# A change to a kernel

A Trainium2 kernel in Tile. Each change is traced through the code before it is run; then its result is given, and at the end why.

## The inputs

From the reference program:

~~~python
kernel_name = 'mk_macaron_d2_jaxref_r4_6ea76e'
~~~

The reference program's inputs, by name, type and shape:

~~~text
L0_attn_x: float32 [8, 1024, 256]
L0_attn_w_qkv: float32 [256, 768]
L0_attn_w_out: float32 [256, 256]
L0_attn_b_out: float32 [256]
L0_ffn_Wr: float32 [256, 8]
L0_ffn_br: float32 [8]
L0_ffn_W_up: float32 [4, 256, 682]
L0_ffn_b_up: float32 [4, 682]
L0_ffn_W_down: float32 [8, 682, 256]
L0_ffn_b_down: float32 [8, 256]
L1_attn_ln_gamma: float32 [256]
L1_attn_ln_beta: float32 [256]
L1_attn_in_proj_w: float32 [1024, 256]
L1_attn_conv_w: float32 [512, 1, 4]
L1_attn_conv_b: float32 [512]
L1_attn_x_proj_w: float32 [96, 512]
L1_attn_dt_proj_w: float32 [512, 64]
L1_attn_dt_proj_b: float32 [512]
L1_attn_A_log: float32 [512, 16]
L1_attn_D: float32 [512]
L1_attn_out_proj_w: float32 [256, 512]
L1_ffn_W_r: float32 [256, 256]
L1_ffn_W_k: float32 [256, 256]
L1_ffn_W_v: float32 [256, 256]
L1_ffn_mu_r: float32 [256]
L1_ffn_mu_k: float32 [256]
~~~

## The kernel

This version passes the check below. Parts that the changes do not touch are left out, as marked.

~~~python
from contextlib import ExitStack
import concourse.bass as bass
import concourse.tile as tile
from concourse import mybir
from concourse.masks import make_identity
from concourse._compat import with_exitstack
F32 = mybir.dt.float32
BF16 = mybir.dt.bfloat16
I32 = mybir.dt.int32
AF = mybir.ActivationFunctionType
ALU = mybir.AluOpType
AX = mybir.AxisListType
# ... lines 13 to 15 left out
D = 256
# ... lines 17 to 21 left out
NF = len(FCH)
# ... lines 23 to 34 left out
class Net:
    def __init__(self, ctx, tc, B, T):
# ... lines 37 to 44 left out
        cp = ctx.enter_context(tc.tile_pool(name="consts", bufs=1))
# ... lines 46 to 83 left out
class Moe:
# ... lines 85 to 87 left out
    def __init__(self, cp, net, Wr, br, W_up, b_up, W_down, b_down):
# ... lines 89 to 101 left out
        self.same = cp.tile([P, self.SC, E], F32, name="same")
        nc.vector.tensor_copy(self.same, one.unsqueeze(1).to_broadcast([P, self.SC, E]))
        self.same = self.same.rearrange("p c e -> p (c e)")
        self.before = cp.tile([P, P], F32, name="before")
        nc.gpsimd.affine_select(
            self.before, self.same, [[1, P]], ALU.is_gt, 0.0, base=0, channel_multiplier=-1
# ... lines 108 to 134 left out
    def steps_front(self, pool, ps, x, b, rows, S, tag, big=None):
        net, nc = self.net, self.net.nc
        NT, T = net.NT, net.T
# ... lines 138 to 185 left out
    def choose(self, S, lo, hi, pool, two, ps):
# ... lines 187 to 224 left out
        nc.vector.tensor_scalar(gt, ST, tf, 0.0, ALU.is_gt, ALU.add, accum_out=ngt)
        eq = pool.tile([P, W], F32, name="eq")
        neq = pool.tile([P, 1], F32, name="neq")
        nc.vector.tensor_scalar(eq, ST, tf, 0.0, ALU.is_equal, ALU.add, accum_out=neq)
        pg = counts(ngt, self.same)
        need = pool.tile([P, 1], F32, name="need")
        nc.vector.tensor_scalar(need, pg, -1.0, float(K), ALU.mult, ALU.add)
        pq = counts(neq, self.before)
# ... lines 233 to 243 left out
        pb = counts(nsel, self.before)
# ... lines 245 to 252 left out
        for t, op, by in ((lo, ALU.bitwise_and, P - 1), (hi, ALU.arith_shift_right, 7)):
# ... lines 254 to 295 left out
    def room(self, st):
        st = st.enter_context
        return (
            st(self.net.tc.tile_pool(name="ch", bufs=1, side="right")),
            st(self.net.tc.tile_pool(name="ch2", bufs=2, side="right")),
# ... lines 301 to 304 left out
    def run(self, S, rows, acc):
# ... lines 306 to 309 left out
        with ExitStack() as st:
# ... lines 311 to 315 left out
            for i in range(2):
                wu = wp.tile([P, KC, NF * P], F32, name=f"wu{i}")
                nc.gpsimd.memset(wu[:, :, F:], 0.0)
                wus.append(wu)
                bus.append(wp.tile([P, NF], F32, name=f"bu{i}"))
                wd = wp.tile([P, NF, D], F32, name=f"wd{i}")
                nc.gpsimd.memset(wd[:, NF - 1, :], 0.0)
                wds.append(wd)
# ... lines 324 to 326 left out
                mids.append(mid)
                wh = wp.tile([P, net.C, 32], BF16, name=f"wh{i}")
                nc.gpsimd.memset(wh, 0.0)
                whs.append(wh)
# ... lines 331 to 368 left out
            def gather(e):
                toks[e] = []
                for j in range(KT):
# ... lines 372 to 376 left out
                    toks[e].append(tk)
# ... lines 378 to 436 left out
class Attention:
    W = 512
    PAIR = 2
    def __init__(self, net, pool, w_qkv, w_out, b_out):
        self.net, nc = net, net.nc
        T, W = net.T, self.W
# ... lines 443 to 469 left out
        for i in range(2):
# ... lines 471 to 473 left out
            self.va.append(v)
# ... lines 475 to 532 left out
        net, nc, pools = self.net, self.net.nc, self.pools
# ... lines 534 to 586 left out
    def steps_qk(self, q, p):
        net, nc, pools = self.net, self.net.nc, self.pools
        T, W = net.T, self.W
        c0 = p * P
        for name in ("q", "k"):
            q.side[name, p] = pools["side"].tile([P, T], F32, name=f"side_{name}")
        for t0 in range(0, T, W):
            for i, name in enumerate(("q", "k")):
# ... lines 595 to 601 left out
                self.pipe.filled(lambda t=q.side[name, p], t0=t0, pq=pq: nc.scalar.copy(
# ... lines 603 to 606 left out
        for name in ("q", "k"):
            nc.sync.dma_start(
                self.padded[name, p % 2].rearrange("g h s t -> (g h) s t")[:, 0:HD, :],
                q.side[name, p],
# ... lines 611 to 669 left out
        nc, W, pools = self.net.nc, self.W, self.pools
# ... lines 671 to 710 left out
        for t0 in range(0, w, W):
# ... lines 712 to 737 left out
    def steps_front(self, moe, x, b, rows, S):
        net, nc, pools = self.net, self.net.nc, self.pools
        NT, T = net.NT, net.T
# ... lines 741 to 793 left out
    class Sequence:
        def __init__(self, b):
            self.b, self.side = b, {}
    class Lists:
        def __init__(self):
            self.lists = []
        def add(self, steps, first=False):
            entry = [next(steps, None), steps]
            self.lists.insert(0 if first else len(self.lists), entry)
            return entry
        def step(self, entry):
            kind = entry[0]
            entry[0] = next(entry[1], None)
            if entry[0] is None:
                self.lists.remove(entry)
# ... lines 809 to 816 left out
    def run(self, pools, load, store):
        net = self.net
        self.pools, self.pipe, work = pools, self.Pipe(), self.Lists()
# ... lines 820 to 827 left out
        for t in range(len(groups) + 1):
# ... lines 829 to 836 left out
            for u in range(U):
                if now:
                    i, k0, k1 = self.rows[u]
                if old:
                    a, j = self.cols[u]
                    q0 = max(a, j * P)
                    pT = pools["pT"].tile([P, HG, self.W], F32, name="pT")
                for part, (ha, hb) in enumerate((((0, 1), (2, 3)), ((2, 3), (0, 1)))):
                    na, nb = ("s1", "s1", "s2", "s2"), ("s2", "s2", "s1", "s1")
                    if not (now and old):
                        ha = hb = range(HG) if part == 0 else ()
                    sa, sb = {}, {}
                    if now:
                        sa = self.logits(
                            na, lambda r: (qT[r, i * P : (i + 1) * P], kT[r, k0:k1]), ha
                        )
                    if old:
                        sb = self.logits(
                            nb, lambda r: (okT[r, j * P : (j + 1) * P], oqT[r, q0 : a + self.W]),
                            hb,
                        )
                    self.pipe.flush()
                    if now:
                        self.maxima(self.rows[u], t, sa)
                    if old:
                        self.weights(self.cols[u], sb, pT)
                    if part == 0:
                        while len(behind) > LAG - bool(old):
                            self.sums(*behind.pop(0))
                        if not now:
                            work.take("pe")
                        work.take("")
                        continue
                    if old:
                        self.causal(self.cols[u], pT)
                        behind.append((self.cols[u], *old, pT))
                    if u == 0 and old:
                        self.less_max(t - 1, 1)
                    elif u == 4 and now:
                        self.less_max(t, 0)
                    else:
                        work.take("pe")
                    work.take("")
                if u == 2 and now:
                    if g == 1:
                        work.drain(qk)
                    if g < NG - 1:
                        self.place(q, g + 1)
                    if g == 0:
                        qk = work.add(self.steps_qk(q, 1), first=True)
                    if g == 2 and nxt:
                        ins = work.add(
                            self.steps_in(nxt, lambda x, b=nxt.b: load(x, b)), first=True
                        )
                if u == 3 and old and old[1] == 0 and old[0].b:
                    work.drain(outs)
                    outs = work.add(self.steps_end(seqs[old[0].b - 1], 0, store))
                if u == 7 and not now:
                    half = work.add(self.steps_out(old[0], 0, self.W))
            if now and g == NG - 1:
                work.drain(ins)
        while behind:
            self.sums(*behind.pop(0))
        work.drain(outs)
        work.drain(half)
        outs = work.add(self.steps_end(seqs[-1], self.W, store))
        work.drain(outs)
        self.pipe.flush()
class need:
    def __init__(self, hold=False, banks=False, when=None, gap=0, **us):
        self.us, self.hold, self.banks, self.when, self.gap = us, hold, banks, when, gap
        self.work = 0.2 + sum(us.values())
class Layer1:
    W = 512
    NP = 8
    G = P // NP
    PARTS = NS // NP
    Q = 4
    RG = 32
    AHEAD = 4
# ... lines 917 to 922 stand in the diff
            return t
        self.mixed = {}
        for n, w, mu in (("r", Wr_t, mu_r), ("k", Wk_t, mu_k)):
            m = column(f"cm_m{n}", mu, KC)
            w0 = pool.tile([P, KC, D], F32, name=f"cm_w{n}0")
            nc.sync.dma_start(w0, w.rearrange("(k p) d -> p k d", p=P))
            w1 = pool.tile([P, KC, D], F32, name=f"cm_w{n}1")
            n1 = pool.tile([P, KC], F32, name=f"cm_n{n}")
            nc.vector.tensor_scalar(n1, m, -1.0, 1.0, ALU.mult, ALU.add)
            for k in range(KC):
                nc.vector.tensor_scalar(w1[:, k, :], w0[:, k, :], n1[:, k : k + 1], None, ALU.mult)
                nc.vector.tensor_scalar(w0[:, k, :], w0[:, k, :], m[:, k : k + 1], None, ALU.mult)
            self.mixed[n] = (w1, w0)
        self.wv = pool.tile([P, KC, D], F32, name="cm_wv")
        nc.sync.dma_start(self.wv, Wv_t.rearrange("(k p) d -> p k d", p=P))
        self.gamma = column("ln_g", ln_gamma, KC)
        self.beta = column("ln_b", ln_beta, KC)
        self.conv_b = column("conv_b", conv_b, NDC)
        self.skip = column("skip", Dp, NDC)
        self.w_in = pool.tile([P, KC, 2 * DI], F32, name="w_in")
        nc.sync.dma_start(self.w_in, in_t.rearrange("(k p) e -> p k e", p=P))
        self.taps = pool.tile([P, NDC, TAPS], F32, name="taps")
        nc.sync.dma_start(self.taps, conv_w.rearrange("(c p) o k -> p c (o k)", p=P))
        self.w_x = pool.tile([P, NDC, RK + 2 * NS], F32, name="w_x")
        nc.sync.dma_start(self.w_x, xp_t.rearrange("(c p) e -> p c e", p=P))
        self.XR = RK + 2 * NS
        self.w_dt = pool.tile([self.XR + 1, DI], F32, name="w_dt")
        nc.gpsimd.memset(self.w_dt[RK : self.XR, :], 0.0)
        nc.sync.dma_start(self.w_dt[0:RK, :], dtp_t)
        nc.sync.dma_start(self.w_dt[self.XR : self.XR + 1, :], dtp_b.unsqueeze(0))
        self.w_out = pool.tile([P, NDC, D], F32, name="w_out")
        nc.sync.dma_start(self.w_out, out_t.rearrange("(c p) e -> p c e", p=P))
        n = DI // self.G
        self.A = pool.tile([P, self.PARTS, n], F32, name="A")
        with net.tc.tile_pool(name="l1_al", bufs=1) as once, net.tc.tile_pool(
            name="l1_a", bufs=1, space=PSUM
        ) as ps:
            al = once.tile([n, self.PARTS, P], F32, name="al")
            a0 = once.tile([n, self.G, NS], F32, name="al0")
            nc.sync.dma_start(a0, A_log.rearrange("(i d) n -> i d n", d=self.G))
            pa = ps.tile([P, self.PARTS, n], F32, name="pa")
            for i in range(self.PARTS):
                nc.vector.tensor_copy(
                    al[:, i, :].rearrange("i (d n) -> i d n", n=self.NP),
                    a0[:, :, i * self.NP : (i + 1) * self.NP],
                )
                nc.tensor.transpose(pa[:, i, :], al[:, i, :], net.ident[0:n, 0:n])
            nc.scalar.activation(self.A, pa, AF.Exp)
        nc.vector.tensor_scalar(self.A, self.A, -1.0, None, ALU.mult)
        one = pool.tile([P, self.G], F32, name="pick1")
        nc.vector.tensor_reduce(
            one, net.ident.rearrange("p (d n) -> p d n", n=self.NP), AX.X, ALU.add
        )
        self.pick = pool.tile([P, self.RG // self.G, self.RG], F32, name="pick")
        nc.gpsimd.memset(self.pick, 0.0)
        for j in range(self.RG // self.G):
            nc.gpsimd.tensor_copy(self.pick[:, j, j * self.G : (j + 1) * self.G], one)
        self.minus = pool.tile([P, 1], F32, name="minus")
        nc.gpsimd.memset(self.minus, -1.0)
    def tables(self):
        self.net.nc.scalar.preload_act_table_set("natural_log_exp_and_others")
    class Pipe:
        def __init__(self):
            self.take = None
        def flush(self):
            if self.take:
                take, self.take = self.take, None
                take()
        def filled(self, take):
            self.flush()
            self.take = take
    def bank(self, pools, shape, name):
        return pools["ps"].tile(shape, F32, name=name, tag="mm")
    def rsqrt(self, small, r, v):
        nc = self.net.nc
        yield need(act=0.6)
        nc.scalar.activation(r, v, AF.Ln)
        nc.scalar.activation(r, r, AF.Exp, scale=-0.5)
        yield need(pool=0.8)
        t = small.tile(list(v.shape), F32, name="newton")
        nc.gpsimd.tensor_tensor(t, r, r, ALU.mult)
        nc.gpsimd.tensor_tensor(t, t, v, ALU.mult)
        nc.gpsimd.tensor_scalar(t, t, -0.5, 1.5, ALU.mult, ALU.add)
        nc.gpsimd.tensor_tensor(r, r, t, ALU.mult)
# ... lines 1007 to 1019 stand in the diff
        self.net.nc.gpsimd.tensor_scalar(off, off, -1.0, None, ALU.mult)
        return off
    def stats(self, small, x, keep):
        nc, NT = self.net.nc, self.net.NT
        st = small.tile([P, NT, 6], F32, name="ln_st")
        mv = small.tile([P, NT, 2], F32, name="ln_mv")
        for c0 in range(0, NT, 2):
            yield need(dve=1.1)
            for c in range(c0, c0 + 2):
                nc.vector.bn_stats(st[:, c, :], x[:, c, :])
            for c in range(c0, c0 + 2):
                nc.vector.bn_aggr(mv[:, c, :], st[:, c, :])
        keep.append(mv)
    def turned(self, pools, pipe, x, scale, offset, put):
        net, nc = self.net, self.net.nc
        pt = last = None
        for c in range(net.NT + 1):
            yield need(pe=0.25, act=0.7, hold=c % 2 == 1)
            if c < net.NT:
                xn = pools["xn"].tile([P, D], F32, name="xn")
                nc.scalar.activation(
                    xn, x[:, c, :], AF.Identity, bias=offset[:, c : c + 1], scale=scale[:, c : c + 1]
                )
            if last is not None:
                if c % 2:
                    pt = self.bank(pools, [P, KC, 2 * P], "tr")
                o = (c - 1) % 2 * P
                for k in range(KC):
                    nc.tensor.transpose(pt[:, k, o : o + P], last[:, k * P : (k + 1) * P], net.ident)
                if c % 2 == 0:
                    pipe.filled(lambda t0=(c - 2) * P, pt=pt: put(t0, 2 * P, pt))
            last = xn
        yield need(act=0.7, banks=True)
        pipe.flush()
    def steps_mix(self, q, pools, pipe, x):
        net, nc = self.net, self.net.nc
        T, W, NT = net.T, self.W, net.NT
        small = pools["small"]
        keep = []
        yield from self.stats(small, x, keep)
        mv, = keep
        yield need(pool=0.3)
        ve = small.tile([P, NT], F32, name="cm_ve")
        nc.gpsimd.tensor_scalar(ve, mv[:, :, 1], 1e-5, None, ALU.add)
        rs = small.tile([P, NT], F32, name="cm_rs")
        yield from self.rsqrt(small, rs, ve)
        off = self.minus_mean(small, mv, rs, "cm_off")
        xT = pools["mixT"].tile([P, KC, 1 + T], F32, name="mixT")
        nc.gpsimd.memset(xT[:, :, 0:1], 0.0)
        yield from self.turned(
            pools, pipe, x, rs, off,
            lambda t0, w, p: nc.scalar.copy(xT[:, :, 1 + t0 : 1 + t0 + w], p),
        )
        for t0 in range(0, T, W):
            ka = []
            for m in range(KC):
                for k in range(KC):
                    yield need(pe=1.7, act=0.6, hold=k == 0)
                    if k == 0:
                        pk = self.bank(pools, [P, W], "pk")
                    for late, w in enumerate(self.mixed["k"]):
                        nc.tensor.matmul(
                            pk, w[:, k, m * P : (m + 1) * P],
                            xT[:, k, t0 + late : t0 + late + W],
                            start=(k + late == 0), stop=(k + late == KC),
                        )
                def squared(pk=pk):
                    a = pools["ka"].tile([P, W], F32, name="ka")
                    nc.scalar.activation(a, pk, AF.Relu)
                    nc.scalar.activation(a, a, AF.Square)
                    ka.append(a)
                pipe.filled(squared)
            got = []
            for i in range(0, W, 2 * P):
                for j in range(2):
                    yield need(pe=1.7, hold=True)
                    if j == 0:
                        pr = self.bank(pools, [P, 2, D], "pr")
                    for k in range(KC):
                        for late, w in enumerate(self.mixed["r"]):
# ... lines 1100 to 1104 left out
                got.append((i, pr))
                pipe.filled(None)
            gates = []
            for i, pr in got:
# ... lines 1109 to 1112 left out
                gates.append((i, r))
# ... lines 1114 to 1129 left out
        yield need(banks=True)
        pipe.flush()
    def steps_before(self, q, pools, pipe, load, keep_x):
        net, nc = self.net, self.net.nc
        T, W, NT = net.T, self.W, net.NT
# ... lines 1135 to 1138 left out
        yield need(gap=4)
# ... lines 1140 to 1145 left out
        yield need(pool=0.3)
# ... lines 1147 to 1158 left out
        yield need(pool=0.7)
# ... lines 1160 to 1171 left out
        for c in range(NDC):
# ... lines 1173 to 1188 left out
            pipe.flush()
            tap = pools["tap"].tile([P, TAPS, P], F32, name="tap")
            for k in range(TAPS):
                nc.scalar.mul(tap[:, k, :], net.ident, self.taps[:, c, k : k + 1])
            o = None
            for t0 in range(0, T, W):
                for k in range(TAPS):
                    if k % 2 == 0:
                        yield need(pe=1.7, act=0.3, hold=k == 0, when=q.room)
                    if o is None:
                        o = pools["uc"].tile([P, T], F32, name="uc")
                    if k == 0:
                        pc = self.bank(pools, [P, W], "pc")
                    nc.tensor.matmul(
                        pc, tap[:, k, :], u[:, k + t0 : k + t0 + W],
                        start=(k == 0), stop=(k == TAPS - 1),
                    )
                pipe.filled(lambda t0=t0, pc=pc: nc.scalar.activation(
                    o[:, t0 : t0 + W], pc, AF.Identity, bias=self.conv_b[:, c : c + 1]
                ))
            yield need(act=0.6, banks=True, gap=1)
            pipe.flush()
            w = W // 2
            for t0 in range(0, T, w):
                yield from self.silu(o[:, t0 : t0 + w], pools["sg"])
            q.uc.append(o)
    def steps_low(self, q, pools, pipe):
        net, nc = self.net, self.net.nc
        T, W = net.T, self.W
        yield need(pool=1.0)
        q.xd = pools["xd"].tile([self.XR + 1, T], F32, name="xd")
        nc.gpsimd.memset(q.xd[self.XR : self.XR + 1, :], 1.0)
        q.bc = pools["dram"].tile([2, NS, T], F32, name="bc")
        for t0 in range(0, T, W):
            for c in range(NDC):
                if c % 2 == 0:
                    yield need(pe=1.7, act=0.6, hold=c == 0)
                if c == 0:
                    px = self.bank(pools, [self.XR, W], "px")
                nc.tensor.matmul(
                    px, self.w_x[:, c, :], q.uc[c][:, t0 : t0 + W],
                    start=(c == 0), stop=(c == NDC - 1),
                )
            def stored(t0=t0, px=px):
                nc.scalar.copy(q.xd[0 : self.XR, t0 : t0 + W], px)
                nc.sync.dma_start(
                    q.bc[:, :, t0 : t0 + W].rearrange("a n t -> (a n) t"),
                    q.xd[RK : self.XR, t0 : t0 + W],
                )
            pipe.filled(stored)
        yield need(banks=True)
        pipe.flush()
        q.sent = True
        yield from self.steps_delta(q, 0, pools, pipe)
    def in_proj(self, q, pools, e0, t0):
        pu = self.bank(pools, [P, self.W], "pu")
        for k in range(KC):
            self.net.nc.tensor.matmul(
                pu, self.w_in[:, k, e0 : e0 + P], q.hT[:, k, t0 : t0 + self.W],
                start=(k == 0), stop=(k == KC - 1),
            )
        return pu
    def steps_delta(self, q, c, pools, pipe):
        net, nc = self.net, self.net.nc
        T, W = net.T, self.W
        yield need(pe=1.7, act=2.4)
        dl = pools["delta"].tile([P, T], F32, name="delta")
        e = du = pools["du"].tile([P, T], F32, name="du")
        for t0 in range(0, T, W):
            pd = self.bank(pools, [P, W], "pd")
            nc.tensor.matmul(
                pd, self.w_dt[:, c * P : (c + 1) * P], q.xd[:, t0 : t0 + W], start=True, stop=True
            )
            def take(t=slice(t0, t0 + W), pd=pd):
                nc.scalar.activation(e[:, t], pd, AF.Abs)
                nc.scalar.activation(dl[:, t], pd, AF.Relu)
            pipe.filled(take)
        yield need(act=1.7, banks=True)
        pipe.flush()
        nc.scalar.activation(e, e, AF.Exp, scale=-1.0)
# ... lines 1269 to 1275 stand in the diff
            nc.scalar.activation(e1[:, 0, :], e1[:, 0, :], AF.Ln)
            yield need(pool=2.2, gap=1)
# ... lines 1278 to 1283 stand in the diff
        yield need(gap=1)
        q.du[c] = self.sent(pools, "du", c, du)
    def sent(self, pools, name, c, t):
        d = pools["dram"].tile([P, self.net.T], F32, name=f"{name}{c}")
        self.net.nc.sync.dma_start(d, t)
        return d
    def steps_gate(self, q, c, pools, pipe):
        nc = self.net.nc
        T, W = self.net.T, self.W
        if c + 1 < NDC:
            yield from self.steps_delta(q, c + 1, pools, pipe)
        q.zs = None
        for t0 in range(0, T, W):
            yield need(pe=1.7, act=0.6)
            if q.zs is None:
                q.zs = pools["zs"].tile([P, T], F32, name="zs")
            pz = self.in_proj(q, pools, DI + c * P, t0)
            pipe.filled(lambda t0=t0, pz=pz: nc.scalar.copy(q.zs[:, t0 : t0 + W], pz))
        yield need(act=0.6, banks=True)
        pipe.flush()
        for t0 in range(0, T, W):
            yield from self.silu(q.zs[:, t0 : t0 + W], pools["sp1"])
    def steps_behind(self, q, pools, pipe, load, store, when):
        net, nc = self.net, self.net.nc
        yield need()
        x = pools["x"].tile([P, net.NT, D], F32, name="xt")
        load(x)
        for c0 in range(0, net.NT, 2):
            for j in range(2):
                yield need(pe=1.7, dve=0.4, hold=j == 0, gap=0 if c0 + j else 8)
                if j == 0:
                    po = self.bank(pools, [P, 2, D], "pp")
                for c in range(NDC):
                    nc.tensor.matmul(
                        po[:, j, :], q.uc[c][:, (c0 + j) * P : (c0 + j + 1) * P],
                        self.w_out[:, c, :], start=(c == 0), stop=(c == NDC - 1),
                    )
            pipe.filled(lambda c0=c0, po=po: nc.vector.tensor_tensor(
                x[:, c0 : c0 + 2, :], x[:, c0 : c0 + 2, :], po, ALU.add
            ))
        q.out = True
        yield need(banks=True)
        pipe.flush()
        yield need(when=when)
        yield from self.steps_mix(q, pools, pipe, x)
        store(x)
    class Sequence:
        def __init__(self, b):
            self.b, self.steps, self.du = b, {}, {}
            self.mixed = self.out = self.low = self.sent = False
            self.rep = {}
    class Steps:
        def __init__(self):
            self.lists, self.wanted, self.rate, self.due, self.last = {}, {}, {}, {}, {}
            self.now = 0
            self.holder = None
        def add(self, name, steps, work=0.0, scans=1):
            assert name not in self.lists
            self.lists[name] = steps
            self.wanted[name] = next(steps)
            self.rate[name], self.due[name] = work / scans, 0.0
            self.last[name] = self.now
        def can(self, name):
            w = self.wanted[name]
            if self.holder not in (None, name) and (w.banks or w.us.get("pe")):
                return False
            return not w.when or w.when()
        def one(self, name):
            w = self.wanted[name]
            self.due[name] -= w.work
            self.last[name] = self.now
            if self.holder == name:
                self.holder = None
            if w.hold:
                self.holder = name
            self.wanted[name] = next(self.lists[name], None)
            if self.wanted[name] is None:
                del self.lists[name], self.wanted[name]
        def turn(self, part):
            self.now += 1
            for name in self.lists:
                self.due[name] += self.rate[name] * part
            for name in self.MOST * sorted(self.lists):
                if name in self.lists and self.can(name) and (
                    self.due[name] > 0 or self.holder == name
                ):
                    if self.now - self.last[name] >= self.wanted[name].gap:
# ... lines 1371 to 1376 left out
    def run(self, pools, load, load_x, keep_x, store):
        net, nc = self.net, self.net.nc
        T, W, B = net.T, self.W, net.B
# ... lines 1380 to 1396 left out
                        ),
                    )
        def rep(b, name, p):
            t = seqs[b].rep[name, p] = pools["rep"].tile([P, T], F32, name=f"{name}{p}")
            src = seqs[b].bc["bc".index(name)][p * self.NP : (p + 1) * self.NP, :]
            nc.sync.dma_start(t, src.unsqueeze(0).to_broadcast([self.G, self.NP, T]))
        def feed(i):
            if i < len(order):
                b, c, l, p = order[i]
                t = spread["du", i - p]
                inputs[i] = (
                    spread.pop(("du", i - p)) if p == self.PARTS - 1
                    else pools["dbu"].tile([P, T], F32, name="dbu")
                )
                nc.gpsimd.tensor_tensor(inputs[i], t, seqs[b].rep["b", p], ALU.mult)
                if (c, l) == (NDC - 1, lines[-1]) and b + 1 < B:
                    rep(b + 1, "b", p)
        def decay(i):
            if i < len(order):
                b, c, l, p = order[i]
                n = c * P // self.G + l
                decays[i] = pools["h"].tile([P, T], F32, name="h")
                nc.scalar.activation(
                    decays[i], spread["dl", i - p], AF.Exp, scale=self.A[:, p, n : n + 1]
                )
        def add_up():
            i0 = summed[0][0]
            b, c, _, _ = order[i0]
            first = i0 % NS == 0
            if first:
                self.py = pools["y"].tile([P, T], F32, name="y")
            for t0 in range(0, T, W):
                for p in range(self.PARTS):
                    for i, hc in summed:
                        l, n = order[i][2:]
                        if n == p:
                            g, j = divmod(l, self.RG // self.G)
                            nc.tensor.matmul(
                                self.py[g * self.RG : (g + 1) * self.RG, t0 : t0 + W],
                                self.pick[:, j, :], hc[:, t0 : t0 + W], start=(j == 0 and p == 0),
                                stop=(j == self.RG // self.G - 1 and p == self.PARTS - 1),
                            )
            summed.clear()
        def close(i):
            b, c = order[i][:2]
            q = seqs[b]
            nc.vector.scalar_tensor_tensor(
                q.uc[c], q.uc[c], self.skip[:, c : c + 1], self.py, ALU.mult, ALU.add
            )
            nc.gpsimd.tensor_tensor(q.uc[c], q.uc[c], q.zs, ALU.mult)
        def before(b):
            q = seqs[b]
            q.room = (lambda: seqs[b - 2].out) if b > 1 else None
            return self.steps_before(
                q, pools, pipe, lambda x: load(x, b), lambda x: keep_x(x, b)
            )
        def behind(b):
            when = (lambda: seqs[b + 2].mixed) if b + 2 < B else None
            return self.steps_behind(
                seqs[b], pools, pipe, lambda x: load_x(x, b), lambda x: store(x, b), when
            )
        self.tables()
        side, pipe = self.Steps(), self.Pipe()
        side.add("2before", before(0))
        side.drain("2before")
        side.add("2low", self.steps_low(seqs[0], pools, pipe))
        side.drain("2low")
        for p in range(self.PARTS):
            rep(0, "b", p)
            rep(0, "c", p)
        for i in range(0, self.AHEAD, self.PARTS):
            fetch(i)
        feed(0)
        feed(1)
        decay(0)
        for i, (b, c, l, p) in enumerate(order):
            k = i % NS
            if k == 2:
                if c == 0:
                    if b > 0:
# ... lines 1477 to 1483 stand in the diff
                    *((30, 8) if c + 1 < NDC else (8, 2)),
                )
            if c == NDC - 1 and b + 1 < B and not seqs[b + 1].low:
                if k == 5:
                    side.drain("2before")
                if "2before" not in side.lists:
                    seqs[b + 1].low = True
                    side.add("2low", self.steps_low(seqs[b + 1], pools, pipe), 33, 6)
            if k == NS - self.AHEAD:
                side.drain("1gate")
                if c == NDC - 1:
                    side.drain("2low")
            if p == 0:
                fetch(i + self.AHEAD)
            decay(i + 1)
            feed(i + 2)
            side.turn(0.5)
            if i % self.Q == 0 and i:
                add_up()
            nc.vector.tensor_tensor_scan(
                decays[i], decays[i], inputs.pop(i), 0.0, ALU.mult, ALU.add
            )
            side.turn(0.5)
            hc = pools["hc"].tile([P, T], F32, name="hc")
            nc.vector.tensor_tensor(hc, decays.pop(i), seqs[b].rep["c", p], ALU.mult)
            summed.append((i, hc))
            if (c, l) == (NDC - 1, lines[-1]) and b + 1 < B:
                rep(b + 1, "c", p)
            if k == 1:
                if i > 1:
                    close(i - 2)
        side.drain("3behind")
        add_up()
        close(len(order) - 1)
        side.add("3behind", behind(B - 1))
        side.drain("3behind")
@with_exitstack
def kernel_body(
    ctx: ExitStack,
    tc: tile.TileContext,
    x: bass.AP,
    w_qkv: bass.AP,
    w_out: bass.AP,
    b_out: bass.AP,
    Wr: bass.AP,
    br: bass.AP,
    W_up: bass.AP,
    b_up: bass.AP,
    W_down: bass.AP,
    b_down: bass.AP,
    ln_gamma: bass.AP,
    ln_beta: bass.AP,
    in_proj_t: bass.AP,
    conv_w: bass.AP,
    conv_b: bass.AP,
    x_proj_t: bass.AP,
    dt_proj_t: bass.AP,
    dt_proj_b: bass.AP,
    A_log: bass.AP,
    Dp: bass.AP,
    out_proj_t: bass.AP,
    Wr_t: bass.AP,
    Wk_t: bass.AP,
    Wv_t: bass.AP,
    mu_r: bass.AP,
    mu_k: bass.AP,
    out: bass.AP,
):
    nc = tc.nc
    B, T, _ = x.shape
    net = Net(ctx, tc, B, T)
    N, NT = net.N, net.NT
    of_moe = ctx.enter_context(ExitStack())
    mcp = of_moe.enter_context(tc.tile_pool(name="moe", bufs=1, side="right"))
    moe = Moe(mcp, net, Wr, br, W_up, b_up, W_down, b_down)
    S = moe.probabilities(mcp)
    dram1 = ctx.enter_context(tc.tile_pool(name="dram1", bufs=1, space=DRAM))
    dram2 = ctx.enter_context(tc.tile_pool(name="dram2", bufs=2, space=DRAM))
    acc = [dram1.tile([N, D], F32, name=f"acc{i}") for i in range(2)]
    rows = [dram1.tile([N, ROW], F32, name=f"rows{i}") for i in range(2)]
# ... lines 1564 to 1568 left out
    with ExitStack() as st:
        at = Attention(net, pool_in(st, "at_w", 1), w_qkv, w_out, b_out)
        with ExitStack() as ro:
            room = moe.room(ro)
            with ExitStack() as ph, tc.manual_schedule():
# ... lines 1574 to 1576 left out
                for b in range(B):
                    xs.append(px.tile([P, NT, D], F32, name="xt"))
# ... lines 1579 to 1581 left out
                while todo or works:
                    if todo and len(works) < 2 and turn % 4 == 0:
                        b = todo.pop(0)
                        works.append((b, moe.steps_front(pool, ps, xs[b], b, rows[0], S, "mm")))
                    turn += 1
                    for b, steps in list(works):
                        if next(steps, 0) == 0:
                            works.remove((b, steps))
# ... lines 1590 to 1594 left out
        with ExitStack() as ph:
            at.places(pool_in(ph, "at_qk", 1), dram1)
            pools = {
                name: pool_in(ph, f"at_{name}", bufs) for name, bufs in (
                    ("x", 3), ("xn", 2), ("xT", 1), ("side", 1), ("pT", 4), ("so", 2), ("oT", 2),
# ... lines 1600 to 1612 left out
    with ExitStack() as st:
# ... lines 1614 to 1623 left out
        pools = {
            name: pool_in(st, f"l1_{name}", bufs) for name, bufs in (
                ("x", 2), ("mixT", 1), ("ka", 2), ("r", 2), ("hT", 2), ("u", 1), ("uc", 2 * NDC),
                ("xd", 1), ("delta", 1), ("du", 1), ("sp1", 1), ("zs", 1),
# ... lines 1628 to 1656 left out
def kernel(**inputs):
# ... lines 1658 to 1664 left out
    for name in _INS:
# ... lines 1666 to 1668 left out
        args.append(nc.dram_tensor(f"in_{name}_dram", a.shape, _mybir.dt.from_np(a.dtype), kind="ExternalInput").ap())
    for i, (shape, dtype) in enumerate(_OUTS):
        dt = _mybir.dt.from_np(_np.dtype(dtype))
        args.append(nc.dram_tensor(f"out_{i}_dram", shape, dt, kind="ExternalOutput").ap())
# ... lines 1673 to 1677 left out
~~~

## The check

Each version is built for the chip and then run in the instruction-level simulator with its race detector on. The run must end, and the outputs must be finite and agree with the reference within bounds. A version can fail by a data race, a semaphore race, a deadlock, NaN or inf, wrong values, a read of memory that it has not written, or a refusal by the build. The simulator fills memory that was never written with NaN and refuses most reads of bytes that still belong to an earlier tile. Tile gives a tile its slot at its first write; tiles of one tag take their slots in the order in which the code first writes them, while other ready work may be reordered; a deadlock over slots is found when the kernel is built. The race detector takes semaphore waits and drains, with what follows from them, as order. Queue order serves between TensorE's matmuls and transposes, except in the row-tile case below; on another engine it does not order a compute instruction's write after an earlier compute instruction's read, whatever the distance. It also counts as data races, when nothing orders them, two engines on one PSUM bank and 32-partition quadrant, reads included; two matmuls from different row tiles of one tiling mode into one bank and quadrant; and two Pool instructions in which different Q7 cores both read or both write the same 16 partitions, the cores being counted from each operand's start partition. A wait on an engine's compute instruction covers its earlier compute instructions. Most reads of SBUF or PSUM bytes last written under another tensor's name are refused, padding included.

## Change 1, to the kernel above

~~~diff
--- before.py
+++ after.py
@@ -917,6 +917,7 @@
     def __init__(self, net, pool, Wr_t, Wk_t, Wv_t, mu_r, mu_k, ln_gamma, ln_beta, in_t, conv_w,
                  conv_b, xp_t, dtp_t, dtp_b, A_log, Dp, out_t):
         self.net, nc = net, net.nc
+        self.busy = []
         def column(name, ap, n):
             t = pool.tile([P, n], F32, name=name)
             nc.sync.dma_start(t, ap.rearrange("(c p) -> p c", p=P))
@@ -1007,13 +1008,15 @@
     def silu(self, x, pool):
         nc = self.net.nc
         w = x.shape[-1]
-        yield need(act=0.2 + 0.002 * w)
+        yield need(act=0.2 + 0.002 * w, when=lambda: pool not in self.busy)
+        self.busy.append(pool)
         s = pool.tile([P, w], F32, name="sigmoid", tag="sp_e1")
         nc.scalar.activation(s, x, AF.Exp, scale=-1.0)
         nc.scalar.activation(s, s, AF.Ln, bias=self.net.ones[:, 0:1])
         yield need(act=0.1 + 0.001 * w, pool=0.1 + 0.0024 * w, gap=1)
         nc.scalar.activation(s, s, AF.Exp, scale=-1.0)
         nc.gpsimd.tensor_tensor(x, x, s, ALU.mult)
+        self.busy.remove(pool)
     def minus_mean(self, small, mv, r, name):
         off = small.tile([P, self.net.NT], F32, name=name)
         self.net.nc.gpsimd.tensor_tensor(off, mv[:, :, 0], r, ALU.mult)
@@ -1269,7 +1272,8 @@
         w = W // 2
         for t0 in range(0, T, w):
             t = slice(t0, t0 + w)
-            yield need(act=1.2, gap=1 if t0 else 0)
+            yield need(act=1.2, gap=1 if t0 else 0, when=lambda: pools["sp1"] not in self.busy)
+            self.busy.append(pools["sp1"])
             e1 = pools["sp1"].tile([P, 2, w], F32, name="sp_e1")
             nc.scalar.activation(e1[:, 0, :], e[:, t], AF.Identity, bias=net.ones[:, 0:1])
             nc.scalar.activation(e1[:, 1, :], e1[:, 0, :], AF.Identity, bias=self.minus)
@@ -1278,6 +1282,7 @@
             nc.gpsimd.tensor_tensor(e1[:, 1, :], e1[:, 1, :], e[:, t], ALU.subtract)
             nc.gpsimd.tensor_tensor(dl[:, t], dl[:, t], e1[:, 0, :], ALU.add)
             nc.gpsimd.tensor_tensor(dl[:, t], dl[:, t], e1[:, 1, :], ALU.subtract)
+            self.busy.remove(pools["sp1"])
         yield need(pool=2.3, gap=1)
         nc.gpsimd.tensor_tensor(du, dl, q.uc[c], ALU.mult)
         q.steps[c] = self.sent(pools, "dl", c, dl)
@@ -1477,7 +1482,7 @@
                         side.drain("3behind")
                         side.add("3behind", behind(b - 1), 85, 56)
                     if b + 1 < B:
-                        side.add("2before", before(b + 1), 175, 48)
+                        side.add("2before", before(b + 1), 215, 48)
             if k == (0 if 0 < c < NDC - 1 else 2):
                 side.add(
                     "1gate", self.steps_gate(seqs[b], c, pools, pipe),
~~~

### Trace

1. Hunks in order.
- `__init__`: adds `self.busy = []`, a Python list; no buffer.
- `silu`, head: the first `need` gains `when=lambda: pool not in self.busy`, then `self.busy.append(pool)`. Pools: `pools["sg"]` (from `steps_before`) and `pools["sp1"]` (from `steps_gate`), tag `sp_e1`.
- `silu`, tail: `self.busy.remove(pool)` after the last GpSimd multiply.
- `steps_delta`, loop head: the same `when` on `pools["sp1"]` and an append; tile `e1`, name `sp_e1`, `[P, 2, w]`.
- `steps_delta`, loop tail: the remove.
- `run`: the `work` argument of `"2before"` goes from 175 to 215, with `scans` 48.
No instruction, operand, shape or semaphore is added or removed; only the emission order can move.

2. Rate. `add` sets `rate = work / scans`: 175/48 = 3.65 before, 215/48 = 4.48 after. `turn(0.5)` runs twice per scan, so `"2before"` spends its work about 1.23 times faster. If its work is W, it ends after about W/4.48 scans instead of W/3.65, subject to `gap`, `holder` and `MOST`.

3. Scan counts. The `close(i - 2)` at `k == 1` and `first = i0 % NS == 0` make one chunk `c` equal NS scans. `steps_low` uses `c % 2` with `NDC`, and `"3behind"` is paced over 56 scans. NS and NDC are defined in omitted lines. With NS = 16 and NDC = 4, `"2before"` is added at scan 2, and 48 scans reach scan 50, which is `c = 3, k = 2`; the forced drain is at `k == 5`, scan 53. At the new rate 175 units are due by 2 + 175/4.48 = scan 41, inside `c = 2`.

4. Consequence. `if "2before" not in side.lists` under `c == NDC - 1` can now add `"2low"` at `k = 0` of the last chunk. `"1gate"` for `c = NDC - 1` is added at `k == 2`, because `0 < c < NDC - 1` is false. `"2low"` ends in `steps_delta(q, 0, ...)`, which takes `sp1` tiles, and `"1gate"` runs `silu(..., pools["sp1"])`. With `("sp1", 1)` and one tag there is one slot for both lists.

5. Question: can two `sp_e1` tiles be open together? Unguarded, gate writes `s`, yields, delta writes `e1` on ScalarE, and `s` is finished later on the same engine, a slot cycle. Guarded: `one` checks `can`, then `next` runs the append and the first writes in a single step. The other list's `when` is false until the remove, which follows the last reader in code order. Gate `t0 = 0`: append, Exp, Ln, yield; delta refused; Exp, multiply, remove; delta `t0 = 0` appends, and so on through the last trip. Under `turn` the tiles never overlap.

6. Question: do the drains honour `when`? The body of `drain` is in lines 1371 to 1376, left out. At `k == NS - AHEAD` the code runs `side.drain("1gate")` and then `side.drain("2low")`. The risky state is `"2low"` between its append and remove while `"1gate"` still waits at a `silu` head. For the last chunk gate is paced `(8, 2)`: added at `k = 2`, its work is due over 2 scans, and the drain comes at `k = NS - 4` (12 for NS = 16). Its cost with T = 2W is 2 × 2.5 + 0.8 + 2 × (1.42 + 2.14), about 13, at rate 4 per scan, so it ends near `k = 6`. Delta holds the pool for one step plus `gap=1`, and `sorted` puts `"1gate"` first, so gate is not starved. Gate is finished before its drain.

7. Question: can the guard block a list for good? Each append is matched by a remove one step later, and that step's `need` has no `when`, no `banks` and no `pe`, so `can` is true whoever is `holder`. Within one list `steps_delta` and `silu` run in sequence. `sg` is used among the printed lines only by `"2before"`, so its guard is always open.

8. Other single-slot tags with an earlier `"2low"`. `delta` and `du`: gate of the last chunk skips `steps_delta` (`c + 1 < NDC` false), and gate `NDC - 2` was drained at `k == NS - AHEAD`, so `dl`, `du` were sent to DRAM first. `xd`: its last reader is the `pd` matmul of that drained gate. `bc` is written in `stored` before `rep(b + 1, ...)` at the last line of the chunk.

9. Faster `"2before"`. `uc` has 2·NDC slots; a new tile waits on `when=q.room`, that is `seqs[b - 2].out`, set after the last `q.uc` matmul. `mixT` has one slot: `"3behind"` waits on `seqs[b + 2].mixed` before `steps_mix`, and an earlier `mixed` only frees it sooner. `hT` has 2 slots for sequences b and b+1. `x` has 2 slots; its use in `steps_before` is in omitted lines.

10. PSUM tag `mm` and the shared `pipe`: `holder` blocks other lists with `banks` or `pe` while a group is open, and `filled` flushes the prior take. The late-bound `o` and `c` are flushed by `pipe.flush()` before they change. These rules hold for any rate, and Tile places the waits.

11. Weighing. No fault is certain. The riskiest point is two lists on the single `sp_e1` slot in the last chunk, closed by `when=lambda: pools["sp1"] not in self.busy` and the pacing of step 6. A slot deadlock through the unseen `drain` remains possible. The forecast is a pass.

Verdict before the run: it passes the check (chance of passing: 76 in 100).

### Result

The version passed the check. It also gave the right result on a Trainium2 chip.

## Why change 1 passed

A near version deadlocked:

~~~text
DeadlockException: Deadlock detected!
Tile sdl_23972 (needed by I-23973, InstDMACopy from kernel.py::1393) is waiting for a slot of tag 'sdl' (without tag= or offset=, a tile's tag is its name) of pool 'l1_sdl' (bufs=3); all of that tag's slots are held by sdl_23834, sdl_23876, sdl_23927.
Tile sigmoid_23916 (needed by I-23917, InstActivation from kernel.py::1012) is waiting for a slot of tag 'sp_e1' of pool 'l1_sp1' (bufs=1); all of that tag's slots are held by sp_e1_23912.
If the tiles on a line above must be live at the same time, raise bufs= for their tag or give some of them another tag.
  line 1673, in kernel: with _tile.TileContext(nc) as tc:
~~~

From that version to this one:

~~~diff
--- before.py
+++ after.py
@@ -918,4 +918,5 @@
                  conv_b, xp_t, dtp_t, dtp_b, A_log, Dp, out_t):
         self.net, nc = net, net.nc
+        self.busy = []
         def column(name, ap, n):
             t = pool.tile([P, n], F32, name=name)
@@ -1008,5 +1009,6 @@
         nc = self.net.nc
         w = x.shape[-1]
-        yield need(act=0.2 + 0.002 * w)
+        yield need(act=0.2 + 0.002 * w, when=lambda: pool not in self.busy)
+        self.busy.append(pool)
         s = pool.tile([P, w], F32, name="sigmoid", tag="sp_e1")
         nc.scalar.activation(s, x, AF.Exp, scale=-1.0)
@@ -1015,4 +1017,5 @@
         nc.scalar.activation(s, s, AF.Exp, scale=-1.0)
         nc.gpsimd.tensor_tensor(x, x, s, ALU.mult)
+        self.busy.remove(pool)
     def minus_mean(self, small, mv, r, name):
         off = small.tile([P, self.net.NT], F32, name=name)
@@ -1270,5 +1273,6 @@
         for t0 in range(0, T, w):
             t = slice(t0, t0 + w)
-            yield need(act=1.2, gap=1 if t0 else 0)
+            yield need(act=1.2, gap=1 if t0 else 0, when=lambda: pools["sp1"] not in self.busy)
+            self.busy.append(pools["sp1"])
             e1 = pools["sp1"].tile([P, 2, w], F32, name="sp_e1")
             nc.scalar.activation(e1[:, 0, :], e[:, t], AF.Identity, bias=net.ones[:, 0:1])
@@ -1279,4 +1283,5 @@
             nc.gpsimd.tensor_tensor(dl[:, t], dl[:, t], e1[:, 0, :], ALU.add)
             nc.gpsimd.tensor_tensor(dl[:, t], dl[:, t], e1[:, 1, :], ALU.subtract)
+            self.busy.remove(pools["sp1"])
         yield need(pool=2.3, gap=1)
         nc.gpsimd.tensor_tensor(du, dl, q.uc[c], ALU.mult)
~~~

The weak place is tag `sp_e1` in `("sp1", 1)`. It has one slot and two users, `e1` in `steps_delta` and `s` in `silu`, each held across a `yield`. `steps_low` ends in `steps_delta`, so `"2low"` and `"1gate"` can both want the slot in the last chunk.

The near version has the same pace of 215 and no guard. Its message shows `sigmoid_23916`, needed by `I-23917`, waiting for the slot held by `sp_e1_23912`. So `silu`'s first Exp was emitted after `e1` was written and before its GpSimd readers, which free the slot: the three numbers between 23912 and 23916 match the three ScalarE writes of `e1`, and 23917 is the Exp on line 1012. The rest of the cycle is not named; those readers likely sit behind work that needs the blocked ScalarE. The `sdl_23972` wait is likely downstream. The build gave no program.

The rule comes from the message: tiles of one tag that are live together need that many slots. The code meets it. `when=lambda: pool not in self.busy` and its twin on `pools["sp1"]` make `can` refuse the other list from `self.busy.append` until `self.busy.remove`, which follows the last GpSimd reader. The closing step has no `when`, `banks` or `pe`, so `can` always allows it.

The original kernel had these lines unguarded. Its slower pace of 175 likely started `"2low"` late enough that the two lists never met.

The trace in hindsight. One detail is false: step 5 says that `one` checks `can`, but `one` never calls it; among the printed lines only `turn` does. The step's conclusion under `turn` stands. Steps 4 and 5 decided it, by finding two lists on one `sp_e1` slot. Step 5 illustrated the order with `s` open first; the message shows the reverse, `e1` holding and `sigmoid` waiting. The guard closes both orders, and no message shows the first. Steps 3 and 6 rested on guessed NS = 16, NDC = 4 and T = 2W; on those, scan 41 and the cost of about 13 recount. Step 6 also rested on the left-out `drain`, and step 9 on left-out uses of `x`. The pass settles that no drain met an open `sp_e1` tile harmfully at these sizes, but not whether `drain` tests `when`.

To carry over. When a change alters the pace of interleaved step lists, list each one-slot tag whose tile is held across a `yield` and used by more than one list. Check in both orders that the second tile's first write is emitted only after the first tile's last reader.
